# A change to a kernel

A Trainium2 kernel in raw Bass. Each change is traced through the code before it is run; then its result is given, and at the end why.

## The inputs

From the reference program:

~~~python
kernel_name = 'mk_dlrm_tower_d1_rec_r8_0c9b43'
~~~

The reference program's inputs, by name, type and shape:

~~~text
dense_ctx: float32 [512, 16]
ids: int32 [512, 32]
tbl_0: float32 [12500, 64]
tbl_1: float32 [12500, 64]
tbl_2: float32 [1250, 64]
tbl_3: float32 [12500, 64]
tbl_4: float32 [1250, 64]
tbl_5: float32 [1250, 64]
tbl_6: float32 [12500, 64]
tbl_7: float32 [1250, 64]
tbl_8: float32 [125000, 64]
tbl_9: float32 [1250, 64]
tbl_10: float32 [1000, 64]
tbl_11: float32 [1000, 64]
tbl_12: float32 [12500, 64]
tbl_13: float32 [1250, 64]
tbl_14: float32 [125000, 64]
tbl_15: float32 [1250, 64]
tbl_16: float32 [125000, 64]
tbl_17: float32 [1000, 64]
tbl_18: float32 [12500, 64]
tbl_19: float32 [12500, 64]
tbl_20: float32 [1250, 64]
tbl_21: float32 [1250, 64]
tbl_22: float32 [1000, 64]
tbl_23: float32 [1250, 64]
tbl_24: float32 [1000, 64]
tbl_25: float32 [1250, 64]
tbl_26: float32 [1250, 64]
tbl_27: float32 [1250, 64]
tbl_28: float32 [1000, 64]
tbl_29: float32 [1000, 64]
tbl_30: float32 [1250, 64]
tbl_31: float32 [1000, 64]
W_top1: float32 [208, 512]
b_top1: float32 [512]
W_top2: float32 [512, 256]
b_top2: float32 [256]
W_top3: float32 [256, 1]
L0_rec_W0: float32 [128, 1024]
L0_rec_b0: float32 [128]
L0_rec_W1: float32 [128, 2048]
L0_rec_b1: float32 [128]
~~~

## The kernel

This version passes the check below.

~~~python
from contextlib import ExitStack
import numpy as np
import concourse.bass as bass
from concourse import mybir
ALU = mybir.AluOpType
ACT = mybir.ActivationFunctionType
F32 = mybir.dt.float32
F32R = mybir.dt.float32r
U32 = mybir.dt.uint32
I32 = mybir.dt.int32
P = 128
F = 32
D = 64
O = 128
H = O // 2
TB = 8
N = TB * D
G = 4
R = P // G
FF = 2 * F
C1 = F // G
LAG = 2
UNROLL = 4
FIRST = LAG + 2
GROUPS = [("exact", [0]), ("pool", [1, 2]), ("vec", [3]), ("pool", [4, 5]), ("vec", [6]), ("pool", [7])]
GN = len(GROUPS)
POOL_SLOTS = [j for kind, slots in GROUPS if kind == "pool" for j in slots]
VEC_SLOTS = [j for kind, slots in GROUPS if kind == "vec" for j in slots]
POOL_GROUPS = [n for n in range(GN) if GROUPS[n][0] == "pool"]
NE = sum(kind == "exact" for kind, _ in GROUPS)
GROUPS_OF_HALF = [sum(slots[0] < C1 // 2 for _, slots in GROUPS), GN]
NP, NV, NG = len(POOL_SLOTS), len(VEC_SLOTS), len(POOL_GROUPS)
def dlrm_tower(nc, dense, ids, offsets, table, Wt1, bt1, Wt2, bt2, Wt3, W0, b0, W1, b1, eye, out):
    B, ND = dense.shape
    TILES = B // TB
    STEPS = TILES + LAG
    BG = B // P
    M1, M2 = Wt1.shape[1], Wt2.shape[1]
    K1, K2 = M1 // P, M2 // P
    GJ = TB * F // P
    LAST = FIRST + (STEPS - 2 * FIRST) // UNROLL * UNROLL
    x_dram = nc.dram_tensor("x_dram", (TILES, FF, N), F32)
    def rows(base, row, step_r, step_g, count):
        return bass.AP(x_dram, base + row * N, [[step_r * N, R], [step_g * N, G], [1, count * N]])
    with ExitStack() as ctx:
        def sb(name, shape, dt=F32):
            return ctx.enter_context(nc.sbuf_tensor(name, shape, dt))
        def pb(name, shape):
            return ctx.enter_context(nc.psum_tensor(name, shape, F32))
        def sem(name):
            return ctx.enter_context(nc.semaphore(name))
        idx = sb("idx", [P, TILES * GJ], I32)
        off = sb("off", [P, 1], I32)
        idx_now = sb("idx_now", [P, UNROLL, GJ], I32)
        emb = sb("emb", [P, UNROLL, GJ, D])
        ident = sb("ident", [P, P])
        w0x = sb("w0x", [P, 4, P])
        w04 = sb("w04", [P, 2, P], F32R)
        w1x = sb("w1x", [P, NE, 2, P])
        w1_hi = sb("w1_hi", [P, C1, 2, P], F32R)
        w1_lo = sb("w1_lo", [P, C1, 2, P], F32R)
        ws = sb("ws", [P, F // 2])
        ws_hi = sb("ws_hi", [P, F // 2], F32R)
        b0_sb = sb("b0_sb", [P, 1])
        b1_sb = sb("b1_sb", [P, 1])
        x4 = sb("x4", [P, 2, N])
        s0 = sb("s0", [P, 2, 4, N])
        x4p = sb("x4p", [P, N])
        z4p = sb("z4p", [P, N])
        s1 = sb("s1", [P, 2, C1, N])
        hid = sb("hid", [H, N])
        hid4 = sb("hid4", [P, 2, 2, N])
        z0 = sb("z0", [P, 2, 2, N])
        z04 = sb("z04", [P, N], F32R)
        z1x = sb("z1x", [P, NE, 2, N])
        z1 = sb("z1", [P, NP, 2, N])
        z1_hi = sb("z1_hi", [P, C1, 2, N], F32R)
        z1_lo = sb("z1_lo", [P, C1, 2, N], F32R)
        junk = sb("junk", [P, 2, TB, D])
        z_flat = z1[:, :, :, :].rearrange("p a k n -> p (a k n)")
        w0 = z_flat[:, 0:F * F]
        w1 = z_flat[:, F * F:F * F + H * F]
        at = F * F + H * F
        w0_flat = z_flat[:, at:at + 16 * F]
        w0s = w0_flat.rearrange("p (i s) -> p s i", s=16)
        w04_flat = z_flat[:, at + 16 * F:at + 24 * F]
        w04s = w04_flat.rearrange("p (v h a i w) -> p v h a i w", v=2, h=2, a=2, w=2)
        h1 = z_flat[:, 0:K1 * B].rearrange("p (k b) -> p k b", k=K1)
        h2 = z_flat[:, K1 * B:(K1 + K2) * B].rearrange("p (k b) -> p k b", k=K2)
        dense_sb = sb("dense_sb", [P, BG, ND])
        zA = sb("zA", [P, B])
        zB = sb("zB", [P, B])
        wtA = sb("wtA", [P, M1])
        wtB = sb("wtB", [P, M1])
        wt2 = sb("wt2", [P, K1, M2])
        wt3 = sb("wt3", [P, K2])
        bt1_sb = sb("bt1_sb", [P, K1])
        bt2_sb = sb("bt2_sb", [P, K2])
        y = sb("y", [1, B])
        out0 = pb("out0", [P, N])
        out1 = pb("out1", [P, 2, N])
        f0 = pb("f0", [P, N])
        f1 = pb("f1", [P, 2, N])
        zv = pb("zv", [P, 2, N])
        wbanks = [out1[:, 0, :], out1[:, 1, :], f1[:, 0, :], f1[:, 1, :]]
        mlp1 = [out0[:, :], f0[:, :], zv[:, 0, :], zv[:, 1, :]]
        mlp2 = [f1[:, 0, :], f1[:, 1, :]]
        mlp3 = out1[0:1, 0, :]
        def w_of(j):
            return wbanks[j // 2][:, j % 2 * 2 * P:(j % 2 + 1) * 2 * P]
        idx_in = sem("idx_in")
        idx_ready = sem("idx_ready")
        idx_copied = sem("idx_copied")
        gathered = [sem(f"gathered{k}") for k in range(UNROLL)]
        stored = [sem(f"stored{k}") for k in range(UNROLL)]
        x4_in = [sem(f"x4_in{k}") for k in range(2)]
        s0_in = [[sem(f"s0_in{k}{h}") for h in range(2)] for k in range(2)]
        pair_in = sem("pair_in")
        s1_in = [[sem(f"s1_in{k}{h}") for h in range(2)] for k in range(2)]
        hid4_in = [sem(f"hid4_in{k}") for k in range(2)]
        w_in = sem("w_in")
        c_in = sem("c_in")
        b_in = sem("b_in")
        m_in = sem("m_in")
        zeroed = sem("zeroed")
        w0s_done = sem("w0s_done")
        ws_done = sem("ws_done")
        transposed = sem("transposed")
        w_hi_done = sem("w_hi_done")
        w_lo_done = sem("w_lo_done")
        dense_t_done = sem("dense_t_done")
        dense_done = sem("dense_done")
        f0_done = sem("f0_done")
        f1_done = sem("f1_done")
        mult0_done = sem("mult0_done")
        f4_done = sem("f4_done")
        mult4_done = sem("mult4_done")
        mult1_done = sem("mult1_done")
        hi0_done = sem("hi0_done")
        hi_pool_done = sem("hi_pool_done")
        hi_vec_done = sem("hi_vec_done")
        hi_first_done = sem("hi_first_done")
        lo0_done = sem("lo0_done")
        lo_pool_done = sem("lo_pool_done")
        lo_vec_done = sem("lo_vec_done")
        lo_first_done = sem("lo_first_done")
        prod0_done = sem("prod0_done")
        prod1_done = sem("prod1_done")
        hid_done = sem("hid_done")
        sum0_done = sem("sum0_done")
        sum1_done = sem("sum1_done")
        m1_done = sem("m1_done")
        h1_done = sem("h1_done")
        m2_done = sem("m2_done")
        h2_done = sem("h2_done")
        m3_done = sem("m3_done")
        y_done = sem("y_done")
        y_out = sem("y_out")
        def steps(eng, body):
            for i in range(FIRST):
                body(i, i)
            with eng.Fori(0, (LAST - FIRST) // UNROLL) as turn:
                for r in range(UNROLL):
                    body(turn * UNROLL + (FIRST + r), FIRST + UNROLL + r)
            for i in range(LAST, STEPS):
                body(i, i)
        def landed(t, model, ring, each):
            return (t - (model % ring - ring)) * (each // ring)
        GATHERS, STORES, X4S, S0S, S1S, HIDS = 16 * GJ, 16, 16, 16, 16, 32
        block = ctx.enter_context(nc.Block())
        @block.sync
        def _(sp):
            sp.dma_start(idx[:, :], ids).then_inc(idx_in, 16)
            sp.dma_start(w0, W0).then_inc(w_in, 16)
            sp.dma_start(ident[:, :], eye).then_inc(c_in, 16)
            sp.dma_start(w1, W1).then_inc(c_in, 16)
            def now(x):
                if not isinstance(x, int):
                    sp.compute_val(x)
                return x
            def base_of(t):
                now(t * (FF * N) * 4)
                return t * (FF * N)
            def store(t, model):
                buf = model % UNROLL
                base, got = base_of(t), now(landed(t, model, UNROLL, GATHERS))
                src = emb[:, buf, :, :].rearrange("p j d -> p (j d)")
                dst = bass.AP(x_dram, base, [[N, F], [GJ * D, G], [F * N, 2], [1, GJ * D]])
                sp.wait_ge(gathered[buf], got)
                sp.dma_start(dst, src.unsqueeze(1).broadcast_to([P, 2, GJ * D])).then_inc(stored[buf], 16)
            def load0(t, model):
                buf = model % 2
                base, kept = base_of(t), now(landed(t, model, UNROLL, STORES))
                copied, used = now(t - 1), now(2 * (t - 1))
                src_x4 = rows(base, 0, 1, 0, 1)
                src_s = [rows(base, 2 * k, 1, 4, 2) for k in range(2)]
                sp.wait_ge(stored[model % UNROLL], kept)
                if model >= 2:
                    sp.wait_ge(f0_done, copied)
                    sp.wait_ge(mult0_done, used)
                sp.dma_start(x4[:, buf, :], src_x4).then_inc(x4_in[buf], 16)
                for k in range(2):
                    sp.dma_start(s0[:, buf, 2 * k:2 * k + 2, :].rearrange("p k n -> p (k n)"), src_s[k]).then_inc(s0_in[buf][k], 16)
            def load_pair(t, model):
                base = base_of(t)
                kept, used = [now(landed(t + a, model + a, UNROLL, STORES)) for a in range(2)], now(t)
                for a in range(2):
                    sp.wait_ge(stored[(model + a) % UNROLL], kept[a])
                if model >= 2:
                    sp.wait_ge(mult4_done, used)
                for part in range(2):
                    for a in range(2):
                        p = part * H + a * R
                        for dst, row in ((x4p, 0), (z4p, F // 2)):
                            src = bass.AP(x_dram, base + (a * FF + row) * N, [[N, F // 2], [0, 2], [1, N]])
                            sp.dma_start(dst[p:p + R, :], src).then_inc(pair_in, 16)
            def load1(t, model):
                buf, n = model % 2, C1 // 2
                base, used = base_of(t), [now(GN * (t - 2) + g) for g in GROUPS_OF_HALF]
                for half in range(2):
                    src = rows(base, half * n, 0, C1, n)
                    if model >= 2:
                        sp.wait_ge(mult1_done, used[half])
                    sp.dma_start(s1[:, buf, half * n:(half + 1) * n, :].rearrange("p c n -> p (c n)"), src).then_inc(s1_in[buf][half], 16)
            def copies(t, model):
                read, made = now(t - 1), now(t + 1)
                if model >= 2:
                    sp.wait_ge(f1_done, read)
                sp.wait_ge(hid_done, made)
                for half in range(2):
                    sp.dma_start(hid4[:, model % 2, half, :],
                                 hid[half * R:(half + 1) * R, :].unsqueeze(1).broadcast_to([R, G, N])).then_inc(hid4_in[model % 2], 16)
            store(0, 0)
            store(1, 1)
            load0(0, 0)
            load_pair(0, 0)
            store(2, 2)
            def body(i, model):
                if model == 0:
                    load0(1, 1)
                    return
                if model + 2 < TILES:
                    store(i + 2, model + 2)
                if model + 1 < TILES:
                    load0(i + 1, model + 1)
                if 0 <= model + 1 - LAG < TILES:
                    load1(i + (1 - LAG), model + 1 - LAG)
                if 0 <= model - 1 < TILES:
                    copies(i - 1, model - 1)
                if model % 2 == 1 and model + 1 < TILES:
                    load_pair(i + 1, model + 1)
                if model == TILES:
                    sp.wait_ge(zeroed, 2)
                    sp.dma_start(wtA[0:ND, :], Wt1[3 * H:3 * H + ND, :]).then_inc(m_in, 16)
                    sp.dma_start(wtA[H:P, :], Wt1[0:H, :]).then_inc(m_in, 16)
                    sp.dma_start(wtB[:, :], Wt1[H:3 * H, :]).then_inc(m_in, 16)
                    sp.dma_start(wt2[:, :, :], Wt2.rearrange("(k p) n -> p k n", p=P)).then_inc(m_in, 16)
                    sp.dma_start(wt3[:, :], Wt3.rearrange("(k p) n -> p (k n)", p=P), allow_slow_non_contiguous=True).then_inc(m_in, 16)
                    sp.dma_start(bt1_sb[:, :], bt1.rearrange("(k p) -> p k", p=P), allow_slow_non_contiguous=True).then_inc(m_in, 16)
                    sp.dma_start(bt2_sb[:, :], bt2.rearrange("(k p) -> p k", p=P), allow_slow_non_contiguous=True).then_inc(m_in, 16)
            steps(sp, body)
            sp.wait_ge(y_done, 1)
            sp.dma_start(out.rearrange("(a b) n -> a (b n)", a=1), y[:, :]).then_inc(y_out, 16)
            sp.wait_ge(y_out, 16)
        @block.gpsimd
        def _(pool):
            nc.gpsimd.memset(wtA[:, :], 0.0).then_inc(zeroed, 1)
            nc.gpsimd.memset(zA[:, :], 0.0).then_inc(zeroed, 1)
            pool.wait_ge(idx_ready, 1)
            def gather(indices, buf, j):
                pool.indirect_dma_start(
                    emb[:, buf, j, :], None, table,
                    bass.IndirectOffsetOnAxis(ap=indices.bitcast(U32), axis=0),
                ).then_inc(gathered[buf], 16)
            for t in range(UNROLL):
                for j in range(GJ):
                    gather(idx[:, t * GJ + j:t * GJ + j + 1], t, j)
            def body(i, model):
                if model + UNROLL < TILES:
                    buf = model % UNROLL
                    pool.wait_ge(stored[buf], landed(i, model, UNROLL, STORES))
                    nc.gpsimd.tensor_copy(idx_now[:, buf, :], idx[:, bass.ds((i + UNROLL) * GJ, GJ)]).then_inc(idx_copied, 1)
                    pool.wait_ge(idx_copied, i + 1)
                def low(k):
                    s = POOL_SLOTS[k]
                    g = [n for n in range(NG) if POOL_SLOTS[k] in GROUPS[POOL_GROUPS[n]][1]][0]
                    pool.wait_ge(hi_pool_done, NG * (i - LAG) + g + 1)
                    nc.gpsimd.tensor_tensor(z1_lo[:, s, :, :], z1[:, k, :, :], z1_hi[:, s, :, :].bitcast(F32),
                                            ALU.subtract).then_inc(lo_pool_done, 1)
                if model >= LAG:
                    low(0)
                    low(1)
                if model + UNROLL < TILES:
                    for j in range(GJ):
                        gather(idx_now[:, buf, j:j + 1], buf, j)
                if model >= LAG:
                    for k in range(2, NP):
                        low(k)
            steps(pool, body)
        @block.scalar
        def _(act):
            act.dma_start(off[:, :], offsets).then_inc(idx_in, 16)
            act.dma_start(b0_sb[:, :], b0.rearrange("(o a) -> o a", a=1)).then_inc(b_in, 16)
            act.dma_start(b1_sb[:, :], b1.rearrange("(o a) -> o a", a=1)).then_inc(b_in, 16)
            act.dma_start(dense_sb[:, :, :], dense.rearrange("(g p) n -> p g n", p=P)).then_inc(b_in, 16)
            def fixed0(t, model):
                act.wait_ge(x4_in[model % 2], landed(t, model, 2, X4S))
                if model > 0:
                    act.wait_ge(mult0_done, 2 * t)
                if model % 2 == 1:
                    act.wait_ge(lo0_done, t + 1)
                nc.scalar.activation(f0[:, :], x4[:, model % 2, :], ACT.Copy).then_inc(f0_done, 1)
            def fixed4(t):
                act.wait_ge(pair_in, 64 * (t + 2))
                act.wait_ge(mult0_done, 2 * t + 2)
                nc.scalar.activation(f0[:, :], x4p[:, :], ACT.Copy).then_inc(f4_done, 2)
            act.wait_ge(transposed, 1)
            nc.scalar.activation(w0x[:, :, :], f1[:, 0, :].rearrange("p (c n) -> p c n", n=P), ACT.Copy).then_inc(w_hi_done, 1)
            act.wait_ge(transposed, 2)
            nc.scalar.activation(w04[:, :, :], f1[:, 1, 0:2 * P].rearrange("p (a n) -> p a n", a=2), ACT.Copy).then_inc(w_hi_done, 1)
            fixed0(0, 0)
            for j in range(C1):
                act.wait_ge(transposed, 3 + j // 2)
                src = w_of(j).rearrange("p (c n) -> p c n", n=P)
                if j < NE:
                    nc.scalar.activation(w1x[:, j, :, :], src, ACT.Copy).then_inc(w_hi_done, 1)
                nc.scalar.activation(w1_hi[:, j, :, :], src, ACT.Copy).then_inc(w_hi_done, 1)
            act.wait_ge(b_in, 16 * 3)
            def fixed1(t, model):
                act.wait_ge(hid4_in[model % 2], landed(t, model, 2, HIDS))
                if model > 0:
                    act.wait_ge(mult1_done, GN * t)
                nc.scalar.activation(f1[:, :, :], hid4[:, model % 2, :, :], ACT.Copy).then_inc(f1_done, 1)
            def hidden(t, model):
                act.wait_ge(prod0_done, 3 * t + 3)
                if model >= 1:
                    act.wait_ge(hid4_in[(model - 1) % 2], landed(t - 1, model - 1, 2, HIDS))
                nc.scalar.activation(hid[:, :], out0[0:H, :], ACT.Relu, bias=b0_sb[0:H, :]).then_inc(hid_done, 1)
            def sums0(t):
                for r in range(TB):
                    done = nc.scalar.activation(junk[H:P, 0, r, :], out0[H:P, r * D:(r + 1) * D], ACT.Relu,
                                                bias=b0_sb[H:P, :], accum_out=zA[H:P, bass.ds(t * TB + r, 1)])
                done.then_inc(sum0_done, 1)
            def sums1(t, model):
                act.wait_ge(prod1_done, C1 * t + C1)
                for r in range(TB):
                    done = nc.scalar.activation(junk[:, 1, r, :], out1[:, model % 2, r * D:(r + 1) * D], ACT.Relu,
                                                bias=b1_sb[:, :], accum_out=zB[:, bass.ds(t * TB + r, 1)])
                done.then_inc(sum1_done, 1)
            def high(t, model, g):
                kind, slots = GROUPS[g]
                a, n = slots[0], len(slots)
                act.wait_ge(mult1_done, GN * t + g + 1)
                if model > 0:
                    act.wait_ge(prod1_done, C1 * (t - 1) + slots[-1] + 1)
                if kind == "pool":
                    k = POOL_SLOTS.index(slots[0])
                    nc.scalar.activation(z1_hi[:, a:a + n, :, :], z1[:, k:k + n, :, :], ACT.Copy).then_inc(hi_pool_done, 1)
                else:
                    nc.scalar.activation(z1_hi[:, a, :, :], zv[:, :, :], ACT.Copy).then_inc(hi_vec_done, 1)
            def high_first(t, model):
                act.wait_ge(mult1_done, GN * t + 1)
                if model > 1:
                    act.wait_ge(prod1_done, C1 * (t - 2) + 1)
                nc.scalar.activation(z1_hi[:, 0, :, :], zv[:, :, :], ACT.Copy).then_inc(hi_first_done, 2)
            def body(i, model):
                t, mt = i - LAG, model - LAG
                pair = model % 2 == 0
                if mt >= 0:
                    fixed1(t, mt)
                if model < TILES and pair:
                    fixed4(i)
                if 1 <= model <= TILES:
                    hidden(i - 1, model - 1)
                if pair:
                    if 1 <= model <= TILES:
                        sums0(i - 1)
                    if model < TILES:
                        act.wait_ge(mult4_done, i + 2)
                        if model > 0:
                            act.wait_ge(prod0_done, 3 * i)
                        nc.scalar.activation(z04[:, :], f0[:, :], ACT.Copy).then_inc(hi0_done, 2)
                if mt >= 1:
                    high(t - 1, mt - 1, 5)
                if not pair:
                    if mt >= 0:
                        high_first(t, mt)
                    if 1 <= model <= TILES:
                        sums0(i - 1)
                if mt >= 0:
                    high(t, mt, 1)
                    high(t, mt, 2)
                if mt >= 2 and pair:
                    sums1(t - 2, mt - 2)
                if model + 1 < TILES:
                    fixed0(i + 1, model + 1)
                if mt >= 2 and not pair:
                    sums1(t - 2, mt - 2)
                if mt >= 0:
                    high(t, mt, 3)
                    high(t, mt, 4)
            steps(act, body)
            high(TILES - 1, TILES - 1, 5)
            for t in (TILES - 2, TILES - 1):
                act.wait_ge(sum1_done, t)
                sums1(t, t)
            act.wait_ge(m_in, 16 * 7)
            for k in range(K1):
                act.wait_ge(m1_done, k + 1)
                nc.scalar.activation(h1[:, k, :], mlp1[k], ACT.Relu, bias=bt1_sb[:, k:k + 1]).then_inc(h1_done, 1)
            for k in range(K2):
                act.wait_ge(m2_done, k + 1)
                nc.scalar.activation(h2[:, k, :], mlp2[k], ACT.Relu, bias=bt2_sb[:, k:k + 1]).then_inc(h2_done, 1)
            act.wait_ge(m3_done, 1)
            nc.scalar.activation(y[:, :], mlp3, ACT.Copy).then_inc(y_done, 1)
        @block.vector
        def _(dve):
            dve.wait_ge(idx_in, 32)
            nc.vector.tensor_tensor(idx[:, :], idx[:, :], off[:, 0:1].broadcast_to([P, TILES * GJ]), ALU.add).then_inc(idx_ready, 1)
            dve.wait_ge(w_in, 16)
            step = F + 1
            def run(at, n):
                return w0[:, at:at + step * (n - 1) + 1:step]
            nc.vector.tensor_tensor(ws[:, :], run(F // 2, F // 2), run(F * (F // 2), F // 2), ALU.add).then_inc(ws_done, 1)
            nc.vector.memset(w04_flat, 0.0).then_inc(ws_done, 1)
            nc.vector.tensor_copy(w0s[:, 0, :], run(0, F))
            for s in range(1, F // 2):
                nc.vector.tensor_tensor(w0s[:, s, 0:F - s], run(s, F - s), run(F * s, F - s), ALU.add)
                last = nc.vector.tensor_tensor(w0s[:, s, F - s:F], run(F * (F - s), s), run(F - s, s), ALU.add)
            last.then_inc(w0s_done, 1)
            dve.wait_ge(ws_done, 2)
            nc.vector.tensor_copy(ws_hi[:, :], ws[:, :]).then_inc(ws_done, 1)
            dve.wait_ge(ws_done, 3)
            for v in range(2):
                for h in range(2):
                    nc.vector.tensor_copy(w04s[:, v, h, v, :, 0], ws_hi[:, :].bitcast(F32))
                    last = nc.vector.tensor_tensor(w04s[:, v, h, v, :, 1], ws[:, :], ws_hi[:, :].bitcast(F32), ALU.subtract)
            last.then_inc(w0s_done, 1)
            def weights_low():
                for j in range(C1):
                    dve.wait_ge(w_hi_done, 2 + NE + j // 2 * 2 + 2)
                    src = w_of(j).rearrange("p (c n) -> p c n", n=P)
                    nc.vector.tensor_tensor(w1_lo[:, j, :, :], src, w1_hi[:, j, :, :].bitcast(F32),
                                            ALU.subtract).then_inc(w_lo_done, 1)
                dve.wait_ge(dense_t_done, 1)
                dve.wait_ge(zeroed, 2)
                nc.vector.tensor_copy(zA[0:ND, :], zv[0:ND, 1, :]).then_inc(dense_done, 1)
            def low(t, v):
                dve.wait_ge(hi_vec_done, NV * t + v + 1)
                a = VEC_SLOTS[v]
                nc.vector.tensor_tensor(z1_lo[:, a, :, :], zv[:, :, :], z1_hi[:, a, :, :].bitcast(F32),
                                        ALU.subtract).then_inc(lo_vec_done, 1)
            def low_first(t):
                dve.wait_ge(hi_first_done, t + 1)
                nc.vector.tensor_tensor(z1_lo[:, 0, :, :], zv[:, :, :], z1_hi[:, 0, :, :].bitcast(F32),
                                        ALU.subtract).then_inc(lo_first_done, 2)
            def mult1(t, mt, g):
                kind, slots = GROUPS[g]
                j, n = slots[0], len(slots)
                if kind == "exact" and mt % 2 == 1:
                    dve.wait_ge(lo_vec_done, NV * t)
                    dst = zv[:, :, :].unsqueeze(1)
                elif kind == "exact":
                    dst = z1x[:, j:j + 1, :, :]
                    if mt > 0:
                        dve.wait_ge(prod1_done, C1 * (t - 1) + j + 1)
                elif kind == "pool":
                    k = POOL_SLOTS.index(j)
                    dst = z1[:, k:k + n, :, :]
                    if mt > 0:
                        dve.wait_ge(lo_pool_done, NP * (t - 1) + k + n)
                else:
                    dst = zv[:, :, :].unsqueeze(1)
                nc.vector.tensor_tensor(dst, s1[:, mt % 2, j:j + n, :].unsqueeze(2).broadcast_to([P, n, 2, N]),
                                        f1[:, :, :].unsqueeze(1).broadcast_to([P, n, 2, N]), ALU.mult).then_inc(mult1_done, 1)
            def body(i, model):
                t, mt = i - LAG, model - LAG
                buf = model % 2
                first_of_pair = model < TILES and model % 2 == 0
                if model < TILES:
                    dve.wait_ge(f0_done, i + 1)
                    for k in range(2):
                        dve.wait_ge(s0_in[buf][k], landed(i, model, 2, S0S))
                        if model > 0:
                            dve.wait_ge(prod0_done, 3 * (i - 1) + k + 1)
                        nc.vector.tensor_tensor(z0[:, k, :, :], s0[:, buf, 2 * k:2 * k + 2, :],
                                                f0[:, :].unsqueeze(1).broadcast_to([P, 2, N]), ALU.mult).then_inc(mult0_done, 1)
                if model == 0:
                    weights_low()
                if mt >= 1:
                    low(t - 1, 1)
                def mult4():
                    dve.wait_ge(f4_done, i + 2)
                    nc.vector.tensor_tensor(f0[:, :], z4p[:, :], f0[:, :], ALU.mult).then_inc(mult4_done, 2)
                def low0():
                    dve.wait_ge(hi0_done, i + 2)
                    nc.vector.tensor_tensor(z04[H:P, :], f0[H:P, :], z04[H:P, :].bitcast(F32), ALU.subtract).then_inc(lo0_done, 2)
                if mt < 0:
                    if first_of_pair:
                        mult4()
                        low0()
                    return
                dve.wait_ge(f1_done, t + 1)
                dve.wait_ge(s1_in[mt % 2][0], landed(t, mt, 2, S1S))
                mult1(t, mt, 0)
                if first_of_pair:
                    mult4()
                mult1(t, mt, 1)
                if first_of_pair:
                    low0()
                if mt % 2 == 1:
                    low_first(t)
                    dve.wait_ge(lo_first_done, t + 1)
                elif mt > 0:
                    dve.wait_ge(lo_vec_done, NV * t)
                mult1(t, mt, 2)
                dve.wait_ge(s1_in[mt % 2][1], landed(t, mt, 2, S1S))
                mult1(t, mt, 3)
                low(t, 0)
                dve.wait_ge(lo_vec_done, NV * t + 1)
                mult1(t, mt, 4)
                mult1(t, mt, 5)
            steps(dve, body)
            low(TILES - 1, 1)
        @block.tensor
        def _(pe):
            pe.wait_ge(c_in, 32)
            pe.wait_ge(w0s_done, 1)
            for k in range(4):
                last = nc.tensor.transpose(f1[:, 0, k * P:(k + 1) * P], w0_flat[:, k::4], ident[:, :])
            last.then_inc(transposed, 1)
            pe.wait_ge(w0s_done, 2)
            for a in range(2):
                last = nc.tensor.transpose(f1[:, 1, a * P:(a + 1) * P], w04_flat[:, a * P:(a + 1) * P], ident[:, :])
            last.then_inc(transposed, 1)
            for n in range(C1 // 2):
                if n >= 2:
                    pe.wait_ge(w_hi_done, n - 1)
                for j in (2 * n, 2 * n + 1):
                    for half in range(2):
                        last = nc.tensor.transpose(w_of(j)[:, half * P:(half + 1) * P],
                                                   w1[:, half * R * F + j:(half + 1) * R * F:C1], ident[:, :])
                last.then_inc(transposed, 1)
            pe.wait_ge(b_in, 16 * 3)
            for g in range(BG):
                last = nc.tensor.transpose(zv[0:ND, 1, g * P:(g + 1) * P], dense_sb[:, g, :], ident[:, :])
            last.then_inc(dense_t_done, 1)
            def pairs0(i, model):
                if model == 0:
                    pe.wait_ge(w_hi_done, 2)
                if model > 0:
                    pe.wait_ge(hid_done, i)
                    pe.wait_ge(sum0_done, i)
                for k in range(2):
                    pe.wait_ge(mult0_done, 2 * i + k + 1)
                    for h in range(2):
                        last = nc.tensor.matmul(out0[:, :], w0x[:, 2 * k + h, :], z0[:, k, h, :],
                                                start=(k == 0 and h == 0), stop=False)
                    last.then_inc(prod0_done, 1)
            def rest0(i, model):
                pe.wait_ge(lo0_done, i + 2 - model % 2)
                nc.tensor.matmul(out0[:, :], w04[:, model % 2, :], z04[:, :], start=False, stop=True).then_inc(prod0_done, 1)
            def split(t, model, j, stop):
                for h in range(2):
                    passes = [(w1_hi, z1_hi), (w1_lo, z1_hi), (w1_hi, z1_lo)]
                    for n, (w, z) in enumerate(passes):
                        last = nc.tensor.matmul(out1[:, model % 2, :], w[:, j, h, :], z[:, j, h, :],
                                                start=(j == 0 and h == 0 and n == 0), stop=(stop and h == 1 and n == 2))
                last.then_inc(prod1_done, 1)
            def first1(t, model):
                if model == 0:
                    pe.wait_ge(w_hi_done, 2 + C1 + NE)
                    pe.wait_ge(w_lo_done, C1)
                if model > 1:
                    pe.wait_ge(sum1_done, t - 1)
                if model % 2 == 1:
                    pe.wait_ge(lo_first_done, t + 1)
                    split(t, model, 0, False)
                    return
                for j in range(NE):
                    pe.wait_ge(mult1_done, GN * t + j + 1)
                    for h in range(2):
                        last = nc.tensor.matmul(out1[:, model % 2, :], w1x[:, j, h, :], z1x[:, j, h, :],
                                                start=(j == 0 and h == 0), stop=False)
                    last.then_inc(prod1_done, 1)
            def top_of_zA():
                pe.wait_ge(m_in, 16 * 7)
                pe.wait_ge(sum0_done, TILES)
                for k in range(K1):
                    nc.tensor.matmul(mlp1[k], wtA[:, k * P:(k + 1) * P], zA[:, :], start=True, stop=False)
            def split1(t, model):
                for j in range(NE, C1):
                    if j in VEC_SLOTS:
                        pe.wait_ge(lo_vec_done, NV * t + VEC_SLOTS.index(j) + 1)
                    else:
                        pe.wait_ge(lo_pool_done, NP * t + POOL_SLOTS.index(j) + 1)
                    split(t, model, j, j == C1 - 1)
            def body(i, model):
                if model < TILES:
                    pairs0(i, model)
                if model >= LAG:
                    first1(i - LAG, model - LAG)
                if model < TILES:
                    rest0(i, model)
                if model >= LAG:
                    split1(i - LAG, model - LAG)
            steps(pe, body)
            top_of_zA()
            pe.wait_ge(sum1_done, TILES)
            for k in range(K1):
                nc.tensor.matmul(mlp1[k], wtB[:, k * P:(k + 1) * P], zB[:, :], start=False, stop=True).then_inc(m1_done, 1)
            for j in range(K2):
                for k in range(K1):
                    pe.wait_ge(h1_done, k + 1)
                    last = nc.tensor.matmul(mlp2[j], wt2[:, k, j * P:(j + 1) * P], h1[:, k, :], start=(k == 0), stop=(k == K1 - 1))
                last.then_inc(m2_done, 1)
            for k in range(K2):
                pe.wait_ge(h2_done, k + 1)
                last = nc.tensor.matmul(mlp3, wt3[:, k:k + 1], h2[:, k, :], start=(k == 0), stop=(k == K2 - 1))
            last.then_inc(m3_done, 1)
_WEIGHTS = ["W_top1", "b_top1", "W_top2", "b_top2", "W_top3", "L0_rec_W0", "L0_rec_b0", "L0_rec_W1", "L0_rec_b1"]
def kernel(**inputs):
    import numpy as _np
    import concourse.bacc as _bacc
    from concourse import mybir as _mybir
    from concourse.bass_utils import run_bass_kernel_spmd as _run
    nc = _bacc.Bacc("TRN2", target_bir_lowering=False, num_devices=1)
    arrays = {}
    def give(name, a):
        arrays[f"in_{name}"] = a
        return nc.dram_tensor(f"in_{name}", a.shape, _mybir.dt.from_np(a.dtype), kind="ExternalInput").ap()
    tables = [inputs[f"tbl_{f}"] for f in range(F)]
    starts = _np.cumsum([0] + [t.shape[0] for t in tables])[:F].astype(_np.int32)
    assert sum(t.shape[0] for t in tables) < 2 ** 24
    dense = give("dense_ctx", _np.ascontiguousarray(inputs["dense_ctx"]))
    lists = _np.asarray(inputs["ids"]).reshape(-1, G, TB // G, F).transpose(3, 1, 0, 2)
    ids = give("ids", _np.ascontiguousarray(lists.reshape(P, -1)))
    offsets = give("offsets", _np.ascontiguousarray(_np.repeat(starts, G)[:, None]))
    table = give("tables", _np.concatenate(tables, axis=0))
    weights = [give(name, _np.ascontiguousarray(inputs[name])) for name in _WEIGHTS]
    eye = give("eye", _np.eye(P, dtype=_np.float32))
    out = nc.dram_tensor("out", (inputs["ids"].shape[0], 1), _mybir.dt.float32, kind="ExternalOutput").ap()
    dlrm_tower(nc, dense, ids, offsets, table, *weights, eye, out)
    r = _run(nc, [arrays], core_ids=[0])
    return r.results[0]["out"]
~~~

## The check

Each version is built for the chip and then run in the instruction-level simulator with its race detector on. The run must end, and the outputs must be finite and agree with the reference within bounds. A version can fail by a data race, a semaphore race, a deadlock, NaN or inf, wrong values, a read of memory that it has not written, or a refusal by the build. The simulator fills memory that was never written with NaN and refuses most reads of bytes that still belong to an earlier tile.

## Change 1, to the kernel above

~~~diff
--- before.py
+++ after.py
@@ -59,7 +59,9 @@
         w1x = sb("w1x", [P, NE, 2, P])
         w1_hi = sb("w1_hi", [P, C1, 2, P], F32R)
         w1_lo = sb("w1_lo", [P, C1, 2, P], F32R)
+        sel = sb("sel", [H, 2, P])
         ws = sb("ws", [P, F // 2])
+        w0n = sb("w0n", [H, P])
         ws_hi = sb("ws_hi", [P, F // 2], F32R)
         b0_sb = sb("b0_sb", [P, 1])
         b1_sb = sb("b1_sb", [P, 1])
@@ -84,7 +86,9 @@
         w0_flat = z_flat[:, at:at + 16 * F]
         w0s = w0_flat.rearrange("p (i s) -> p s i", s=16)
         w04_flat = z_flat[:, at + 16 * F:at + 24 * F]
+        w0n_flat = z_flat[:, at + 24 * F:at + 26 * F]
         w04s = w04_flat.rearrange("p (v h a i w) -> p v h a i w", v=2, h=2, a=2, w=2)
+        xn = z1x[0:H, 0, :, :]
         h1 = z_flat[:, 0:K1 * B].rearrange("p (k b) -> p k b", k=K1)
         h2 = z_flat[:, K1 * B:(K1 + K2) * B].rearrange("p (k b) -> p k b", k=K2)
         dense_sb = sb("dense_sb", [P, BG, ND])
@@ -115,6 +119,7 @@
         stored = [sem(f"stored{k}") for k in range(UNROLL)]
         x4_in = [sem(f"x4_in{k}") for k in range(2)]
         s0_in = [[sem(f"s0_in{k}{h}") for h in range(2)] for k in range(2)]
+        xn_in = [sem(f"xn_in{k}") for k in range(2)]
         pair_in = sem("pair_in")
         s1_in = [[sem(f"s1_in{k}{h}") for h in range(2)] for k in range(2)]
         hid4_in = [sem(f"hid4_in{k}") for k in range(2)]
@@ -123,6 +128,7 @@
         b_in = sem("b_in")
         m_in = sem("m_in")
         zeroed = sem("zeroed")
+        xn_zero = sem("xn_zero")
         w0s_done = sem("w0s_done")
         ws_done = sem("ws_done")
         transposed = sem("transposed")
@@ -130,9 +136,11 @@
         w_lo_done = sem("w_lo_done")
         dense_t_done = sem("dense_t_done")
         dense_done = sem("dense_done")
+        sel_done = sem("sel_done")
         f0_done = sem("f0_done")
         f1_done = sem("f1_done")
         mult0_done = sem("mult0_done")
+        multn_done = sem("multn_done")
         f4_done = sem("f4_done")
         mult4_done = sem("mult4_done")
         mult1_done = sem("mult1_done")
@@ -166,6 +174,8 @@
                 body(i, i)
         def landed(t, model, ring, each):
             return (t - (model % ring - ring)) * (each // ring)
+        def spread(t, model):
+            return landed(t, model, 2, HIDS) - (HIDS if model % 2 == 0 else 0)
         GATHERS, STORES, X4S, S0S, S1S, HIDS = 16 * GJ, 16, 16, 16, 16, 32
         block = ctx.enter_context(nc.Block())
         @block.sync
@@ -201,12 +211,17 @@
                 sp.dma_start(x4[:, buf, :], src_x4).then_inc(x4_in[buf], 16)
                 for k in range(2):
                     sp.dma_start(s0[:, buf, 2 * k:2 * k + 2, :].rearrange("p k n -> p (k n)"), src_s[k]).then_inc(s0_in[buf][k], 16)
+            def load_rest(t):
+                src = bass.AP(x_dram, (t * FF + F // 2) * N, [[N, F // 2], [1, N]])
+                sp.wait_ge(stored[t], STORES)
+                sp.wait_ge(xn_zero, 1)
+                sp.dma_start(xn[G - 1:H:G, t, :], src).then_inc(xn_in[t], 16)
             def load_pair(t, model):
                 base = base_of(t)
-                kept, used = [now(landed(t + a, model + a, UNROLL, STORES)) for a in range(2)], now(t)
+                kept, used = [now(landed(t + a, model + a, UNROLL, STORES)) for a in range(2)], now(t - 2)
                 for a in range(2):
                     sp.wait_ge(stored[(model + a) % UNROLL], kept[a])
-                if model >= 2:
+                if model >= 4:
                     sp.wait_ge(mult4_done, used)
                 for part in range(2):
                     for a in range(2):
@@ -233,11 +248,12 @@
             store(0, 0)
             store(1, 1)
             load0(0, 0)
-            load_pair(0, 0)
+            load_rest(0)
             store(2, 2)
             def body(i, model):
                 if model == 0:
                     load0(1, 1)
+                    load_rest(1)
                     return
                 if model + 2 < TILES:
                     store(i + 2, model + 2)
@@ -245,7 +261,7 @@
                     load0(i + 1, model + 1)
                 if 0 <= model + 1 - LAG < TILES:
                     load1(i + (1 - LAG), model + 1 - LAG)
-                if 0 <= model - 1 < TILES:
+                if 1 <= model - 1 < TILES:
                     copies(i - 1, model - 1)
                 if model % 2 == 1 and model + 1 < TILES:
                     load_pair(i + 1, model + 1)
@@ -264,6 +280,7 @@
             sp.wait_ge(y_out, 16)
         @block.gpsimd
         def _(pool):
+            nc.gpsimd.memset(xn[:, :, :], 0.0).then_inc(xn_zero, 1)
             nc.gpsimd.memset(wtA[:, :], 0.0).then_inc(zeroed, 1)
             nc.gpsimd.memset(zA[:, :], 0.0).then_inc(zeroed, 1)
             pool.wait_ge(idx_ready, 1)
@@ -307,17 +324,20 @@
                 act.wait_ge(x4_in[model % 2], landed(t, model, 2, X4S))
                 if model > 0:
                     act.wait_ge(mult0_done, 2 * t)
-                if model % 2 == 1:
-                    act.wait_ge(lo0_done, t + 1)
+                if 1 <= model <= 2:
+                    act.wait_ge(multn_done, t)
+                elif model % 2 == 1:
+                    act.wait_ge(lo0_done, t - 1)
                 nc.scalar.activation(f0[:, :], x4[:, model % 2, :], ACT.Copy).then_inc(f0_done, 1)
             def fixed4(t):
-                act.wait_ge(pair_in, 64 * (t + 2))
+                act.wait_ge(pair_in, 64 * t)
                 act.wait_ge(mult0_done, 2 * t + 2)
                 nc.scalar.activation(f0[:, :], x4p[:, :], ACT.Copy).then_inc(f4_done, 2)
             act.wait_ge(transposed, 1)
             nc.scalar.activation(w0x[:, :, :], f1[:, 0, :].rearrange("p (c n) -> p c n", n=P), ACT.Copy).then_inc(w_hi_done, 1)
             act.wait_ge(transposed, 2)
-            nc.scalar.activation(w04[:, :, :], f1[:, 1, 0:2 * P].rearrange("p (a n) -> p a n", a=2), ACT.Copy).then_inc(w_hi_done, 1)
+            nc.scalar.activation(w04[:, :, :], f1[:, 1, 0:2 * P].rearrange("p (a n) -> p a n", a=2), ACT.Copy)
+            nc.scalar.activation(w0n[:, :], f1[0:H, 1, 2 * P:3 * P], ACT.Copy).then_inc(w_hi_done, 1)
             fixed0(0, 0)
             for j in range(C1):
                 act.wait_ge(transposed, 3 + j // 2)
@@ -327,14 +347,15 @@
                 nc.scalar.activation(w1_hi[:, j, :, :], src, ACT.Copy).then_inc(w_hi_done, 1)
             act.wait_ge(b_in, 16 * 3)
             def fixed1(t, model):
-                act.wait_ge(hid4_in[model % 2], landed(t, model, 2, HIDS))
-                if model > 0:
-                    act.wait_ge(mult1_done, GN * t)
+                act.wait_ge(hid4_in[model % 2], spread(t, model))
+                act.wait_ge(mult1_done, GN * t)
                 nc.scalar.activation(f1[:, :, :], hid4[:, model % 2, :, :], ACT.Copy).then_inc(f1_done, 1)
             def hidden(t, model):
                 act.wait_ge(prod0_done, 3 * t + 3)
-                if model >= 1:
-                    act.wait_ge(hid4_in[(model - 1) % 2], landed(t - 1, model - 1, 2, HIDS))
+                if model == 1:
+                    act.wait_ge(f1_done, 1)
+                elif model > 1:
+                    act.wait_ge(hid4_in[(model - 1) % 2], spread(t - 1, model - 1))
                 nc.scalar.activation(hid[:, :], out0[0:H, :], ACT.Relu, bias=b0_sb[0:H, :]).then_inc(hid_done, 1)
             def sums0(t):
                 for r in range(TB):
@@ -366,18 +387,18 @@
             def body(i, model):
                 t, mt = i - LAG, model - LAG
                 pair = model % 2 == 0
-                if mt >= 0:
+                if mt >= 1:
                     fixed1(t, mt)
-                if model < TILES and pair:
+                if LAG <= model < TILES and pair:
                     fixed4(i)
                 if 1 <= model <= TILES:
                     hidden(i - 1, model - 1)
                 if pair:
                     if 1 <= model <= TILES:
                         sums0(i - 1)
-                    if model < TILES:
-                        act.wait_ge(mult4_done, i + 2)
-                        if model > 0:
+                    if LAG <= model < TILES:
+                        act.wait_ge(mult4_done, i)
+                        if model > LAG:
                             act.wait_ge(prod0_done, 3 * i)
                         nc.scalar.activation(z04[:, :], f0[:, :], ACT.Copy).then_inc(hi0_done, 2)
                 if mt >= 1:
@@ -422,7 +443,7 @@
             def run(at, n):
                 return w0[:, at:at + step * (n - 1) + 1:step]
             nc.vector.tensor_tensor(ws[:, :], run(F // 2, F // 2), run(F * (F // 2), F // 2), ALU.add).then_inc(ws_done, 1)
-            nc.vector.memset(w04_flat, 0.0).then_inc(ws_done, 1)
+            nc.vector.memset(z_flat[:, at + 16 * F:at + 26 * F], 0.0).then_inc(ws_done, 1)
             nc.vector.tensor_copy(w0s[:, 0, :], run(0, F))
             for s in range(1, F // 2):
                 nc.vector.tensor_tensor(w0s[:, s, 0:F - s], run(s, F - s), run(F * s, F - s), ALU.add)
@@ -430,12 +451,16 @@
             last.then_inc(w0s_done, 1)
             dve.wait_ge(ws_done, 2)
             nc.vector.tensor_copy(ws_hi[:, :], ws[:, :]).then_inc(ws_done, 1)
+            nc.vector.tensor_copy(w0n_flat[:, G - 1::G], ws[:, :])
             dve.wait_ge(ws_done, 3)
             for v in range(2):
                 for h in range(2):
                     nc.vector.tensor_copy(w04s[:, v, h, v, :, 0], ws_hi[:, :].bitcast(F32))
                     last = nc.vector.tensor_tensor(w04s[:, v, h, v, :, 1], ws[:, :], ws_hi[:, :].bitcast(F32), ALU.subtract)
             last.then_inc(w0s_done, 1)
+            dve.wait_ge(c_in, 32)
+            nc.vector.tensor_copy(sel[:, :, :].rearrange("p h (r g) -> p (h r) g", g=G),
+                                  ident[0:H, 0:H].unsqueeze(2).broadcast_to([H, H, G])).then_inc(sel_done, 1)
             def weights_low():
                 for j in range(C1):
                     dve.wait_ge(w_hi_done, 2 + NE + j // 2 * 2 + 2)
@@ -462,7 +487,9 @@
                     dst = zv[:, :, :].unsqueeze(1)
                 elif kind == "exact":
                     dst = z1x[:, j:j + 1, :, :]
-                    if mt > 0:
+                    if mt == 0:
+                        dve.wait_ge(prod0_done, 6)
+                    else:
                         dve.wait_ge(prod1_done, C1 * (t - 1) + j + 1)
                 elif kind == "pool":
                     k = POOL_SLOTS.index(j)
@@ -476,7 +503,7 @@
             def body(i, model):
                 t, mt = i - LAG, model - LAG
                 buf = model % 2
-                first_of_pair = model < TILES and model % 2 == 0
+                first_of_pair = LAG <= model < TILES and model % 2 == 0
                 if model < TILES:
                     dve.wait_ge(f0_done, i + 1)
                     for k in range(2):
@@ -485,20 +512,20 @@
                             dve.wait_ge(prod0_done, 3 * (i - 1) + k + 1)
                         nc.vector.tensor_tensor(z0[:, k, :, :], s0[:, buf, 2 * k:2 * k + 2, :],
                                                 f0[:, :].unsqueeze(1).broadcast_to([P, 2, N]), ALU.mult).then_inc(mult0_done, 1)
+                if model < 2:
+                    dve.wait_ge(xn_in[model], 16)
+                    nc.vector.tensor_tensor(xn[:, model, :], xn[:, model, :], f0[0:H, :], ALU.mult).then_inc(multn_done, 1)
                 if model == 0:
                     weights_low()
                 if mt >= 1:
                     low(t - 1, 1)
                 def mult4():
-                    dve.wait_ge(f4_done, i + 2)
+                    dve.wait_ge(f4_done, i)
                     nc.vector.tensor_tensor(f0[:, :], z4p[:, :], f0[:, :], ALU.mult).then_inc(mult4_done, 2)
                 def low0():
-                    dve.wait_ge(hi0_done, i + 2)
+                    dve.wait_ge(hi0_done, i)
                     nc.vector.tensor_tensor(z04[H:P, :], f0[H:P, :], z04[H:P, :].bitcast(F32), ALU.subtract).then_inc(lo0_done, 2)
                 if mt < 0:
-                    if first_of_pair:
-                        mult4()
-                        low0()
                     return
                 dve.wait_ge(f1_done, t + 1)
                 dve.wait_ge(s1_in[mt % 2][0], landed(t, mt, 2, S1S))
@@ -531,7 +558,8 @@
             last.then_inc(transposed, 1)
             pe.wait_ge(w0s_done, 2)
             for a in range(2):
-                last = nc.tensor.transpose(f1[:, 1, a * P:(a + 1) * P], w04_flat[:, a * P:(a + 1) * P], ident[:, :])
+                nc.tensor.transpose(f1[:, 1, a * P:(a + 1) * P], w04_flat[:, a * P:(a + 1) * P], ident[:, :])
+            last = nc.tensor.transpose(f1[0:H, 1, 2 * P:3 * P], w0n_flat, ident[:, :])
             last.then_inc(transposed, 1)
             for n in range(C1 // 2):
                 if n >= 2:
@@ -558,7 +586,11 @@
                                                 start=(k == 0 and h == 0), stop=False)
                     last.then_inc(prod0_done, 1)
             def rest0(i, model):
-                pe.wait_ge(lo0_done, i + 2 - model % 2)
+                if model < 2:
+                    pe.wait_ge(multn_done, model + 1)
+                    nc.tensor.matmul(out0[:, :], w0n[:, :], xn[:, model, :], start=False, stop=True).then_inc(prod0_done, 1)
+                    return
+                pe.wait_ge(lo0_done, i - model % 2)
                 nc.tensor.matmul(out0[:, :], w04[:, model % 2, :], z04[:, :], start=False, stop=True).then_inc(prod0_done, 1)
             def split(t, model, j, stop):
                 for h in range(2):
@@ -595,6 +627,14 @@
                     else:
                         pe.wait_ge(lo_pool_done, NP * t + POOL_SLOTS.index(j) + 1)
                     split(t, model, j, j == C1 - 1)
+            def select1():
+                pe.wait_ge(hid_done, 1)
+                pe.wait_ge(sel_done, 1)
+                pe.wait_ge(w_hi_done, 2 + C1 + NE)
+                pe.wait_ge(w_lo_done, C1)
+                for half in range(2):
+                    last = nc.tensor.matmul(f1[:, half, :], sel[:, half, :], hid[:, :], start=True, stop=True)
+                last.then_inc(f1_done, 1)
             def body(i, model):
                 if model < TILES:
                     pairs0(i, model)
@@ -602,6 +642,8 @@
                     first1(i - LAG, model - LAG)
                 if model < TILES:
                     rest0(i, model)
+                if model == 0:
+                    select1()
                 if model >= LAG:
                     split1(i - LAG, model - LAG)
             steps(pe, body)
~~~

### Trace

1. The diff, hunk by hunk.
- Buffers: `sel` [64,2,128] and `w0n` [64,128] are new. `w0n_flat` views z1 columns 3840..3903. `xn` views z1x partitions 0..63.
- Semaphores: `xn_in[2]`, `xn_zero`, `sel_done` and `multn_done` are new. `spread` is a new count helper.
- SP: `load_rest` for tiles 0 and 1 replaces `load_pair(0,0)`. The pair bound becomes t-2. `copies` starts at tile 1.
- Pool: a memset of `xn`.
- ACT: new f0 guards, shifted pair counts, a `w0n` copy that takes over the `w04` increment, `fixed1` from tile 1, and a new `hidden` guard.
- DVE: wider memset, `w0n_flat`, `sel`, the `xn` product, a guard on z1x, shifted counts.
- PE: a transpose into f1 bank 1 columns 256..383, a `w0n` matmul in `rest0`, and `select1` into both f1 banks.

2. Space. The four `mlp1` banks bound M1 by 512 and B by 512; the two `mlp2` banks bound M2 by 256; `wtA[H:P]` beside `wtA[0:ND]` suggests ND ≤ 64. With B=512 the bytes per partition are:
- idx, off, idx_now, emb, ident, w0x, w04, w1x: 512+4+32+2048+512+2048+1024+1024 = 7204.
- w1_hi and w1_lo 16384, ws pair 128, biases 8: 23724.
- x4 4096, s0 16384, x4p and z4p 4096, s1 32768: 81068.
- hid 2048, hid4 8192, z0 8192, z04 2048, z1x 4096, z1 20480: 126124.
- z1_hi and z1_lo 65536, junk 4096, dense_sb 1024: 196780.
- zA, zB, wtA, wtB 8192, wt2 4096, small 32, y 2048: 211148.

The additions are 1024+512, giving 212684. The Trainium skill gives about 208 KiB usable, 212992. Padding the six small tensors to 32 bytes adds 148, giving 212832. It just fits in this worst case.

3. Is the value of the replaced term right? `ws[:, i]` is the weight sum for the pair (i, i+16). `w0n_flat[:, G-1::G]` puts it in column 4i+3, and the memset of columns up to `at + 26 * F` = 3904 zeroes the rest. After the transpose, w0n[4i+3, o] = ws[o, i]. `load_rest` puts row 16+i in xn partition 4i+3, and f0 partition 4i+3 holds row i. The matmul sums ws·x_i·x_(i+16), and every other row is zero times finite. The term is right.

4. Who writes `xn` before use? Pool clears it, SP waits `xn_zero` 1 and `stored[t]` 16, and the DMA increments `xn_in[t]`. DVE waits 16 on it. The DMA destination steps four partitions in dim 0 and columns later; the Trainium skill says a DMA takes the partition from dim 0, and it restricts unit row steps to compute engines. The two tiles use separate columns and separate semaphores. Source and destination both hold 16×512 elements.

5. Weights. DVE writes `w0n_flat` after `ws_done` 2, so memset and ws are complete. PE waits `w0s_done` 2, which a later DVE instruction increments. ACT copies `w04` and then `w0n`; the increment on the second covers the first on a strict FIFO engine. `w_hi_done` still totals 2+8+1 = 11, and `transposed` still counts 1, 2, then four more. The transpose for n=3 into f1 bank 1 waits `w_hi_done` 2, after both reads. The columns 256..383 do not meet 0..255.

6. f0 reuse. fixed0(1) waits `multn_done` 1 and fixed0(2) waits 2, so the xn products have read f0. fixed0(3) waits `lo0_done` 2, the first low0, at tile 2. fixed0(5) waits 4. Tile 4 follows an odd tile whose only f0 readers are counted in `mult0_done` 8. All guards match.

7. Pair counts. One load_pair gives eight DMAs, 128. At tile 2: `pair_in` 64·2 = 128, `f4_done` 2, `mult4_done` 2, `hi0_done` 2, `lo0_done` 2. At tile 4: 256 and 4s. load_pair(4) waits `mult4_done` 2, after tile 2 used x4p and z4p. z04 at tile 2 has no earlier reader, and at tile 4 waits `prod0_done` 12, after tile 3's matmul. Fori models start at 8, so every count remains linear; the last pair is loaded as before.

8. `select1`. The copy of ident into sel gives sel[k, half, 4r+g] = 1 for k = 32·half+r, exactly the layout that `copies` makes in hid4. The grouping (h r) has strides 128 and 4, with 32·4 = 128, so it flattens. DVE waits `c_in` 32 for ident. PE waits `sel_done`, `hid_done` 1, `w_hi_done` 11 and `w_lo_done` 8, so every reader of f1's weights has finished before its banks are written. The operands are fp32 in SBUF on partitions 0..63, the outputs one bank each, each with start=True.

9. Can `f1_done` be met by two engines' increments? PE makes 1. ACT's first increment is fixed1(1), which waits `mult1_done` 6; those products follow DVE's wait for `f1_done` 1. The increments are therefore ordered. DVE at tile 1 waits 2, from ACT. copies(3) waits 2, after fixed1(1) read slot 1. No ambiguity.

10. hid and hid4. hidden(1) waits `f1_done` 1, so select1 has read hid. hidden(2) waits spread(1,1) = (1+1)·16 = 32 on slot 1, which copies(1) supplies. spread(2,2) = 64-32 = 32 on slot 0, supplied by copies(2). spread(3,3) = 64 and spread(4,4) = 64 match second uses. For its slot copies(2) needs only `f1_done` 1 and slot 0 is unused. The removed copies(0) leaves no waiter.

11. z1x handover. mult1(0,0) overwrites xn's bytes; DVE waits `prod0_done` 6, which includes both xn matmuls. Later even tiles wait on `prod1_done` as before.

12. Could the new waits close a cycle?
- PE body 0: pairs0(0), rest0(0) needs multn 1, select1 needs hidden(0) and w_lo_done 8. DVE body 0 supplies multn, then runs weights_low on transposes PE has already issued.
- ACT body 0 ends with fixed0(1), needing multn 1; body 1 does hidden(0), which needs `prod0_done` 3 from before select1.
- PE body 1 makes prod0 4, 5, 6 with multn 2. DVE body 2 does mult0(2) with prod0 5, then waits `f1_done` 1 and prod0 6.
- ACT body 2: fixed4(2) needs mult0 6 and load_pair(2), issued in SP body 1; hidden(1) follows; `mult4_done` 2 comes from DVE after mult1 group 0. SP's copies(1) comes in body 2, after those loads.

Everything proceeds.

13. Forecast. No fault was found. The riskiest new access is `select1`'s write over the f1 banks, closed by `pe.wait_ge(w_lo_done, C1)` with `w_hi_done` 11. The remaining risk is the narrow space margin and the strided-partition DMA. A pass is expected.

Verdict before the run: it passes the check (chance of passing: 87 in 100).

### Result

The version failed with a data race.

~~~text
RaceCondition: Single-core race (core 0)
WRITE(zA) without proper synchronization with prior op WRITE(zA) which is Pool instruction #7, but this WRITE is only synchronized with Pool instructions through #5.
Prior Instruction I-463 :  PL Memset out=[dt.float32@zA_set:[[512, 128], [1, 512]]] mode=Const constant=0  update:S[zeroed]++1
Current Instruction I-805 : ACT Activation out=[dt.float32@junk_set+65536:[[1024, 64], [1, 64]], dt.float32@zA_set+32768:[[512, 64], [1, 1]]] in=[dt.float32@out0_set+32768:[[512, 64], [1, 64]], dt.float32@b0_sb_set+64:[[1, 64], [1, 1]], 1, 0] func=ActivationFunctionType.Relu 
~~~

## Trying a fix

The message says that an ACT Relu activation with its accumulator output in partitions 64..127 of `zA` is not ordered after Pool instruction #7, `nc.gpsimd.memset(zA[:, :], 0.0)`; ACT is synchronized with Pool only through #5. The write is the first `sums0`, in ACT body 1. Before the change, ACT body 0 waited `mult4_done` 2, and DVE made that product after `weights_low()`, which waits `zeroed` 2. The narrowed `if LAG <= model < TILES` removes that wait for tile 0. Its replacement, `multn_done`, is incremented before `weights_low()`, and `prod0_done` 3 rests only on that product, so neither carries the `zA` memset. A repair can order ACT after `zeroed` 2. A direct wait before `steps` covers every `sums0` call and keeps the new early product.

~~~diff
--- before.py
+++ after.py
@@ -347,4 +347,5 @@
                 nc.scalar.activation(w1_hi[:, j, :, :], src, ACT.Copy).then_inc(w_hi_done, 1)
             act.wait_ge(b_in, 16 * 3)
+            act.wait_ge(zeroed, 2)
             def fixed1(t, model):
                 act.wait_ge(hid4_in[model % 2], spread(t, model))
~~~

Both increments of `zeroed` come from Pool's opening memsets, which wait for nothing, so the new wait cannot close a cycle, and 2 is the final count. It orders every accumulator write after the clearing of `zA`. No buffer or increment is added. f0, hid, f1 and z1x have their own waits. A hidden fault in the strided load or the selection matmul remains the main risk. Chance of passing: 88 in 100.

The patched version passed the check.

The run confirms that the wait cures the reported race and that no further fault shows in the simulator; the patched version was not run on a chip. It keeps the whole change. It holds ACT from body 0 on, though only `sums0` needs it, so a wait before the first `sums0` would do. "rests only on that product" is too narrow: `pairs0(0)` also waits `mult0_done` 1 and 2 and `w_hi_done` 2. None of these carries the memset.

## Why change 1 failed

The rule comes from the message and the Trainium skill's GPSIMD page: a Pool instruction's completion gates whatever waits on its semaphore, and nothing that ACT had waited for covered this memset. The gathers that feed tile 0 follow the memset in Pool's order, but that page says Pool order is no barrier between cores. A late memset would erase a sum; the long path from gather to `sums0` makes that improbable. Harm on a chip is not run.

The trace in hindsight. Step 2 counted the bytes of `zA`, but no step asked what orders its writes, and none visited `zeroed` or `sums0`. Step 7 recounted the shifted `mult4_done` values, and step 10 closed with "The removed copies(0) leaves no waiter". Neither asked what else the dropped tile-0 `act.wait_ge(mult4_done, i + 2)` had ordered. Step 12 walked ACT body 1 through `hidden(0)` for deadlock only and stopped before the `sums0(0)` that follows.

The printed code showed the fault: `zeroed` is waited on by SP and DVE alone, and the new `multn_done` increment stands just above the call of `weights_low()`. Listing what ACT knows at `sums0(0)` would have left the `zA` memset out.

Step 13's "No fault was found" and its choice of `select1` as the riskiest access were therefore wrong. The counts of `pair_in` in step 7 and of `spread` in step 10 hold on recount, and the patched version passed with them unchanged.

To carry over. When a change drops a wait or an early trip of a handshake, list everything that wait ordered indirectly, including one-time clears, and check that each engine's first later access to the cleared bytes, read or write, still has a chain to the clear's completion. An increment placed before the other engine's wait on the clear's semaphore does not by itself carry that order.
